# Attention phase: shift-row transfer reissued from the scalar queue, and the V projection repositioned in the TensorE turn

A Trainium2 kernel in raw Bass, reviewed for correctness before it was run.

## The reference

~~~python
import numpy as np
import jax
import jax.numpy as jnp
def _softmax(x, axis=-1):
    return jax.nn.softmax(x, axis=axis)
def _gelu(x):
    return jax.nn.gelu(x, approximate=True)
def _silu(x):
    return jax.nn.silu(x)
def _sigmoid(x):
    return jax.nn.sigmoid(x)
def _layernorm(x, axis=-1, eps=1e-05):
    m = jnp.mean(x, axis=axis, keepdims=True)
    v = jnp.var(x, axis=axis, keepdims=True)
    return (x - m) / jnp.sqrt(v + eps)
def _scatter_add(tgt, idx, src, axis=0):
    return tgt.at[idx].add(src)
def _segment_sum(src, seg, n):
    return jax.ops.segment_sum(src, seg, n)
kernel_name = 'mk_xattn_ffn_d2_seqx_r4_d2b562'
def setup_inputs(seed: int=0):
    np.random.seed(seed)
    _w = jnp.asarray
    def _rec_inputs():
        import jax
        import jax.numpy as jnp
        _rk = jax.random.key(seed)
        x = -0.0002928 + 1 * jax.random.normal(jax.random.fold_in(_rk, 1), (16, 128, 256), jnp.float32)
        _lenS = 128 - jax.random.randint(jax.random.fold_in(_rk, 7), (16,), 0, max(1, 128 // 4) + 1, jnp.int32)
        _lenS2 = 128 - jax.random.randint(jax.random.fold_in(_rk, 8), (16,), 0, max(1, 128 // 4) + 1, jnp.int32)
        _ctx_1024P = jax.random.normal(jax.random.fold_in(_rk, 11), (16, 16, 256), jnp.float32)
        _ctx_1024c = jax.random.dirichlet(jax.random.fold_in(_rk, 511), 0.3 * jnp.ones((16,), jnp.float32), (16, 128))
        _ctx_1024t = jnp.einsum('bsk,bkd->bsd', _ctx_1024c, _ctx_1024P)
        _ctx_1024t = _ctx_1024t * jax.lax.rsqrt(jnp.mean(jnp.square(_ctx_1024t)) + 1e-12) * 0.953939
        ctx_1024 = -1.39393e-06 + 0.999914 * (_ctx_1024t + 0.3 * jax.random.normal(jax.random.fold_in(_rk, 611), (16, 128, 256), jnp.float32))
        return (x, ctx_1024)
    x, ctx_1024 = _rec_inputs()
    def _L0_xattn_setup():
        import jax, jax.numpy as jnp
        import numpy as np
        NUM_HEADS = 16
        def _split_heads(x, h):
            B, S, D = x.shape
            return x.reshape(B, S, h, D // h).transpose(0, 2, 1, 3)
        key = jax.random.key(seed)
        ks = jax.random.split(key, 7)
        B, S, D = (2, 512, 256)
        scale = 1.0 / np.sqrt(D)
        return {'queries': jax.random.normal(ks[0], (B, S, D), jnp.float32), 'keys': jax.random.normal(ks[1], (B, S, D), jnp.float32), 'values': jax.random.normal(ks[2], (B, S, D), jnp.float32), 'Wq': jax.random.normal(ks[3], (D, D), jnp.float32) * scale, 'Wk': jax.random.normal(ks[4], (D, D), jnp.float32) * scale, 'Wv': jax.random.normal(ks[5], (D, D), jnp.float32) * scale, 'Wo': jax.random.normal(ks[6], (D, D), jnp.float32) * scale}
    _L0_xattn_all = _L0_xattn_setup()
    _L0_xattn_in = {k: v for k, v in _L0_xattn_all.items() if k in ('Wq', 'Wk', 'Wv', 'Wo')}
    del _L0_xattn_all
    def _L0_ffn_setup():
        import jax, jax.numpy as jnp
        import numpy as np
        LN_EPS = 1e-05
        def layernorm(x, g, b):
            mu = jnp.mean(x, axis=-1, keepdims=True)
            var = jnp.mean((x - mu) ** 2, axis=-1, keepdims=True)
            return (x - mu) * jax.lax.rsqrt(var + LN_EPS) * g + b
        def act_quant_fake(x):
            scale = 127.0 / jnp.clip(jnp.max(jnp.abs(x), axis=-1, keepdims=True), 1e-05)
            return jnp.clip(jnp.round(x * scale), -128.0, 127.0) / scale
        def weight_quant_fake(w):
            scale = 1.0 / jnp.clip(jnp.mean(jnp.abs(w)), 1e-05)
            return jnp.clip(jnp.round(w * scale), -1.0, 1.0) / scale
        def bitlinear(x, w, b):
            dqx = act_quant_fake(x)
            dqw = weight_quant_fake(w)
            return jnp.einsum('btd,hd->bth', dqx, dqw) + b
        key = jax.random.key(seed)
        ks = jax.random.split(key, 5)
        B, T, D, H = (8, 1024, 256, 1024)
        return {'x': jax.random.normal(ks[0], (B, T, D), dtype=jnp.float32), 'ln1_g': jnp.ones((D,), jnp.float32), 'ln1_b': jnp.zeros((D,), jnp.float32), 'w1': jax.random.normal(ks[1], (H, D), dtype=jnp.float32) * (1.0 / np.sqrt(D)), 'b1': jax.random.normal(ks[2], (H,), dtype=jnp.float32) * 0.02, 'ln2_g': jnp.ones((H,), jnp.float32), 'ln2_b': jnp.zeros((H,), jnp.float32), 'w2': jax.random.normal(ks[3], (D, H), dtype=jnp.float32) * (1.0 / np.sqrt(H)), 'b2': jax.random.normal(ks[4], (D,), jnp.float32) * 0.02}
    _L0_ffn_all = _L0_ffn_setup()
    _L0_ffn_in = {k: v for k, v in _L0_ffn_all.items() if k in ('ln1_g', 'ln1_b', 'w1', 'b1', 'ln2_g', 'ln2_b', 'w2', 'b2')}
    del _L0_ffn_all
    def _L1_xattn_setup():
        import jax, jax.numpy as jnp
        import numpy as np
        B, S, DIM, NH = (2, 512, 256, 8)
        DH = DIM // NH
        GATE_SOFT_CAP = 15.0
        BACKEND_EPS = 5e-05
        NORM_EPS = 1e-06
        def _mlstm_parallel(q, k, v, i_pre, f_pre):
            log_fg = jax.nn.log_sigmoid(f_pre)
            lf_cs = jnp.cumsum(log_fg, axis=-1)
            lf = jnp.concatenate([jnp.zeros_like(lf_cs[..., :1]), lf_cs], axis=-1)
            log_d = lf[..., 1:, None] - lf[..., None, 1:] + i_pre[..., None, :]
            t_idx = jnp.arange(q.shape[2])
            mask = t_idx[:, None] >= t_idx[None, :]
            log_d = jnp.where(mask, log_d, -jnp.inf)
            m = jnp.max(log_d, axis=-1, keepdims=True)
            d_mat = jnp.exp(log_d - m)
            scores = jnp.einsum('bhtd,bhsd->bhts', q, k) * (1.0 / np.sqrt(DH))
            s_mat = scores * d_mat
            denom = jnp.maximum(jnp.abs(jnp.sum(s_mat, axis=-1, keepdims=True)), jnp.exp(-m)) + BACKEND_EPS
            return jnp.einsum('bhts,bhsd->bhtd', s_mat, v) / denom
        key = jax.random.key(seed)
        kq, kk, kv, kw = jax.random.split(key, 4)
        q = jax.random.normal(kq, (B, S, DIM), dtype=jnp.float32)
        k = jax.random.normal(kk, (B, S, DIM), dtype=jnp.float32)
        v = jax.random.normal(kv, (B, S, DIM), dtype=jnp.float32)
        ifgate_w = 0.02 * jax.random.normal(kw, (2 * NH, 3 * DIM), dtype=jnp.float32)
        ifgate_b = jnp.concatenate([jnp.full((NH,), -10.0, dtype=jnp.float32), jnp.linspace(3.0, 6.0, NH, dtype=jnp.float32)])
        outnorm_w = jnp.zeros((DIM,), dtype=jnp.float32)
        return {'q': q, 'k': k, 'v': v, 'ifgate_w': ifgate_w, 'ifgate_b': ifgate_b, 'outnorm_w': outnorm_w}
    _L1_xattn_all = _L1_xattn_setup()
    _L1_xattn_in = {k: v for k, v in _L1_xattn_all.items() if k in ('ifgate_w', 'ifgate_b', 'outnorm_w')}
    del _L1_xattn_all
    def _L1_ffn_setup():
        import jax, jax.numpy as jnp
        import numpy as np
        key = jax.random.key(seed)
        ks = jax.random.split(key, 5)
        B, S, D_in, D_out, E, R = (4, 256, 256, 256, 8, 16)
        x = jax.random.normal(ks[0], (B, S, D_in), dtype=jnp.float32)
        weight = jax.random.normal(ks[1], (D_out, D_in), dtype=jnp.float32) / np.sqrt(D_in)
        gate_w = jax.random.normal(ks[2], (E, D_in), dtype=jnp.float32) / np.sqrt(D_in)
        lora_U = jax.random.normal(ks[3], (E, R, D_in), dtype=jnp.float32) / np.sqrt(D_in)
        lora_V = jax.random.normal(ks[4], (E, D_out, R), dtype=jnp.float32) / np.sqrt(R)
        return {'x': x, 'weight': weight, 'gate_w': gate_w, 'lora_U': lora_U, 'lora_V': lora_V}
    _L1_ffn_all = _L1_ffn_setup()
    _L1_ffn_in = {k: v for k, v in _L1_ffn_all.items() if k in ('weight', 'gate_w', 'lora_U', 'lora_V')}
    del _L1_ffn_all
    return {'x': x, 'ctx_1024': ctx_1024, 'L0_xattn_Wq': _L0_xattn_in['Wq'], 'L0_xattn_Wk': _L0_xattn_in['Wk'], 'L0_xattn_Wv': _L0_xattn_in['Wv'], 'L0_xattn_Wo': _L0_xattn_in['Wo'], 'L0_ffn_ln1_g': _L0_ffn_in['ln1_g'], 'L0_ffn_ln1_b': _L0_ffn_in['ln1_b'], 'L0_ffn_w1': _L0_ffn_in['w1'], 'L0_ffn_b1': _L0_ffn_in['b1'], 'L0_ffn_ln2_g': _L0_ffn_in['ln2_g'], 'L0_ffn_ln2_b': _L0_ffn_in['ln2_b'], 'L0_ffn_w2': _L0_ffn_in['w2'], 'L0_ffn_b2': _L0_ffn_in['b2'], 'L1_xattn_ifgate_w': _L1_xattn_in['ifgate_w'], 'L1_xattn_ifgate_b': _L1_xattn_in['ifgate_b'], 'L1_xattn_outnorm_w': _L1_xattn_in['outnorm_w'], 'L1_ffn_weight': _L1_ffn_in['weight'], 'L1_ffn_gate_w': _L1_ffn_in['gate_w'], 'L1_ffn_lora_U': _L1_ffn_in['lora_U'], 'L1_ffn_lora_V': _L1_ffn_in['lora_V']}
def reference(x, ctx_1024, L0_xattn_Wq, L0_xattn_Wk, L0_xattn_Wv, L0_xattn_Wo, L0_ffn_ln1_g, L0_ffn_ln1_b, L0_ffn_w1, L0_ffn_b1, L0_ffn_ln2_g, L0_ffn_ln2_b, L0_ffn_w2, L0_ffn_b2, L1_xattn_ifgate_w, L1_xattn_ifgate_b, L1_xattn_outnorm_w, L1_ffn_weight, L1_ffn_gate_w, L1_ffn_lora_U, L1_ffn_lora_V):
    import jax
    import jax.numpy as jnp
    def _L0_xattn_ref(queries, keys, values, Wq, Wk, Wv, Wo):
        import jax, jax.numpy as jnp
        import numpy as np
        NUM_HEADS = 16
        def _split_heads(x, h):
            B, S, D = x.shape
            return x.reshape(B, S, h, D // h).transpose(0, 2, 1, 3)
        h = NUM_HEADS
        q = _split_heads(queries @ Wq, h)
        k = _split_heads(keys @ Wk, h)
        v = _split_heads(values @ Wv, h)
        dh = q.shape[-1]
        scores = jnp.einsum('bhqd,bhkd->bhqk', q, k) / jnp.sqrt(jnp.float32(dh))
        attn = jax.nn.softmax(scores, axis=-1)
        y = jnp.einsum('bhqk,bhkd->bhqd', attn, v)
        B, _, S, _ = y.shape
        y = y.transpose(0, 2, 1, 3).reshape(B, S, h * dh)
        return y @ Wo
    def _L0_ffn_ref(x, ln1_g, ln1_b, w1, b1, ln2_g, ln2_b, w2, b2):
        import jax, jax.numpy as jnp
        import numpy as np
        LN_EPS = 1e-05
        def layernorm(x, g, b):
            mu = jnp.mean(x, axis=-1, keepdims=True)
            var = jnp.mean((x - mu) ** 2, axis=-1, keepdims=True)
            return (x - mu) * jax.lax.rsqrt(var + LN_EPS) * g + b
        def act_quant_fake(x):
            scale = 127.0 / jnp.clip(jnp.max(jnp.abs(x), axis=-1, keepdims=True), 1e-05)
            return jnp.clip(jnp.round(x * scale), -128.0, 127.0) / scale
        def weight_quant_fake(w):
            scale = 1.0 / jnp.clip(jnp.mean(jnp.abs(w)), 1e-05)
            return jnp.clip(jnp.round(w * scale), -1.0, 1.0) / scale
        def bitlinear(x, w, b):
            dqx = act_quant_fake(x)
            dqw = weight_quant_fake(w)
            return jnp.einsum('btd,hd->bth', dqx, dqw) + b
        h = layernorm(x, ln1_g, ln1_b)
        h = bitlinear(h, w1, b1)
        h = jax.nn.gelu(h, approximate=False)
        h = layernorm(h, ln2_g, ln2_b)
        h = bitlinear(h, w2, b2)
        return h
    def _L1_xattn_ref(q, k, v, ifgate_w, ifgate_b, outnorm_w):
        import jax, jax.numpy as jnp
        import numpy as np
        B, S, DIM, NH = (2, 512, 256, 8)
        DH = DIM // NH
        GATE_SOFT_CAP = 15.0
        BACKEND_EPS = 5e-05
        NORM_EPS = 1e-06
        def _mlstm_parallel(q, k, v, i_pre, f_pre):
            log_fg = jax.nn.log_sigmoid(f_pre)
            lf_cs = jnp.cumsum(log_fg, axis=-1)
            lf = jnp.concatenate([jnp.zeros_like(lf_cs[..., :1]), lf_cs], axis=-1)
            log_d = lf[..., 1:, None] - lf[..., None, 1:] + i_pre[..., None, :]
            t_idx = jnp.arange(q.shape[2])
            mask = t_idx[:, None] >= t_idx[None, :]
            log_d = jnp.where(mask, log_d, -jnp.inf)
            m = jnp.max(log_d, axis=-1, keepdims=True)
            d_mat = jnp.exp(log_d - m)
            scores = jnp.einsum('bhtd,bhsd->bhts', q, k) * (1.0 / np.sqrt(DH))
            s_mat = scores * d_mat
            denom = jnp.maximum(jnp.abs(jnp.sum(s_mat, axis=-1, keepdims=True)), jnp.exp(-m)) + BACKEND_EPS
            return jnp.einsum('bhts,bhsd->bhtd', s_mat, v) / denom
        b, s, dim = q.shape
        gate_in = jnp.concatenate([q, k, v], axis=-1)
        pre = gate_in @ ifgate_w.T + ifgate_b
        pre = GATE_SOFT_CAP * jnp.tanh(pre / GATE_SOFT_CAP)
        i_pre = pre[..., :NH].transpose(0, 2, 1)
        f_pre = pre[..., NH:].transpose(0, 2, 1)
        qh = q.reshape(b, s, NH, DH).transpose(0, 2, 1, 3)
        kh = k.reshape(b, s, NH, DH).transpose(0, 2, 1, 3)
        vh = v.reshape(b, s, NH, DH).transpose(0, 2, 1, 3)
        h = _mlstm_parallel(qh, kh, vh, i_pre, f_pre)
        rrms = jax.lax.rsqrt(jnp.mean(h * h, axis=-1, keepdims=True) + NORM_EPS)
        gain = (1.0 + outnorm_w).reshape(1, NH, 1, DH)
        h = h * rrms * gain
        return h.transpose(0, 2, 1, 3).reshape(b, s, dim)
    def _L1_ffn_ref(x, weight, gate_w, lora_U, lora_V):
        import jax, jax.numpy as jnp
        import numpy as np
        scaling = 1.0 / lora_U.shape[1]
        B, S, D_in = x.shape
        xt = x.reshape(-1, D_in)
        gate = jax.nn.softmax(xt @ gate_w.T, axis=-1)
        base = xt @ weight.T
        t = jnp.einsum('nh,erh->ner', xt, lora_U)
        lora = jnp.einsum('ne,eor,ner->no', gate, lora_V, t)
        out = base + scaling * lora
        return out.reshape(B, S, -1)
    x = x + _L0_xattn_ref(_layernorm(x, axis=-1), ctx_1024, ctx_1024, L0_xattn_Wq, L0_xattn_Wk, L0_xattn_Wv, L0_xattn_Wo)
    x = x + _L0_ffn_ref(_layernorm(x, axis=-1), L0_ffn_ln1_g, L0_ffn_ln1_b, L0_ffn_w1, L0_ffn_b1, L0_ffn_ln2_g, L0_ffn_ln2_b, L0_ffn_w2, L0_ffn_b2)
    x = x + _L1_xattn_ref(_layernorm(x, axis=-1), ctx_1024, ctx_1024, L1_xattn_ifgate_w, L1_xattn_ifgate_b, L1_xattn_outnorm_w)
    x = x + _L1_ffn_ref(_layernorm(x, axis=-1), L1_ffn_weight, L1_ffn_gate_w, L1_ffn_lora_U, L1_ffn_lora_V)
    return x
_drawn_inputs = setup_inputs
def setup_inputs(seed=0):
    import zlib
    import numpy as np
    out = dict(_drawn_inputs(seed))
    spreads = {'L0_ffn_ln1_g': (1.0, 0.2),
     'L0_ffn_ln1_b': (0.0, 0.1),
     'L0_ffn_ln2_g': (1.0, 0.2),
     'L0_ffn_ln2_b': (0.0, 0.1),
     'L1_xattn_outnorm_w': (0.0, 0.1)}
    factors = {'L0_ffn_b1': 2.799,
     'L0_ffn_b2': 3.796,
     'L1_ffn_gate_w': 5.731,
     'L1_ffn_lora_U': 3.982,
     'L1_ffn_lora_V': 3.971}
    for name, (base, spread) in spreads.items():
        noise = np.random.default_rng([zlib.crc32(name.encode()), seed]).standard_normal(out[name].shape)
        drawn = base * np.exp(spread * noise) if base else spread * noise
        out[name] = jnp.asarray(drawn.astype(out[name].dtype))
    for name, factor in factors.items():
        out[name] = (out[name] * factor).astype(out[name].dtype)
    return out
~~~

## The kernel before

This version passed the check below.

Parts that the change does not touch are left out, as marked.

~~~python
from contextlib import ExitStack
import concourse.bass as bass
from concourse import mybir
F32 = mybir.dt.float32
BF16 = mybir.dt.bfloat16
ALU = mybir.AluOpType
ACT = mybir.ActivationFunctionType
AX_X = mybir.AxisListType.X
NB, S, D = 16, 128, 256
KC = D // 128
H0, DH0 = 16, 16
H1, DH1 = 8, 32
F = 1024
FC = F // 128
E, R = 8, 16
ER = E * R
NM = D + ER + E
EPS = 1e-5
MAGIC = 12582912.0
PARTS = 3
STACK = 6 * DH0
LOADED = 7 * 16
STORED = 2 * 16
GP = 2
NG = NB // GP
# ... lines 26 to 56 left out
def build(nc, A):
    ctx = ExitStack()
    with ctx:
        def sb(name, shape, dt=F32):
            return ctx.enter_context(nc.sbuf_tensor(name, shape, dt))
        def sem(name):
            return ctx.enter_context(nc.semaphore(name))
        scr_q = nc.dram_tensor("scr_q", [NG, PARTS, GP, 128, KC * S], BF16, kind="Internal").ap()
        scr_k = nc.dram_tensor("scr_k", [NG, PARTS, GP, 128, KC * S], BF16, kind="Internal").ap()
        X = sb("X", [128, NB, D])
        CTXT = sb("CTXT", [128, KC, NB * S])
        QT = sb("QT", [128, KC, NB * S])
        wqk = sb("wqk", [128, KC, 2 * D]); wvo = sb("wvo", [128, KC, 2 * D])
        wq, wk = wqk[:, :, 0:D], wqk[:, :, D:2 * D]
        wv, wo = wvo[:, :, 0:D], wvo[:, :, D:2 * D]
        w1f = sb("w1f", [128, KC, F]); w2f = sb("w2f", [128, FC, D])
        w1q = sb("w1q", [128, KC, F], BF16); w2q = sb("w2q", [128, FC, D], BF16)
# ... lines 74 to 96 left out
        flatq = QT[:].rearrange("p c t -> p (c t)").bitcast(BF16).rearrange("p (n h t) -> p n h t", n=4, h=H0)
        qst = [sb(f"qst{i}", [128, H0, S], BF16)[:] for i in range(2)] + [flatq[:, i] for i in range(2)]
        kst = [sb(f"kst{i}", [128, H0, S], BF16)[:] for i in range(2)] + [flatq[:, 2 + i] for i in range(2)]
        cTb = [sb(f"cTb{i}", [128, KC, S]) for i in range(4)]
        vx = [sb(f"vx{i}", [128, H0, 32]) for i in range(2)]
        pT = sb("pT", [128, 4, 512])
        negm = sb("negm", [128, H0], BF16)
        negmT = [sb(f"negmT{i}", [H0, S], BF16) for i in range(2)]
        yT = sb("yT", [128, 512]); rl = sb("rl", [128, H0])
        yb = sb("yb", [128, D]); yT2 = sb("yT2", [128, KC, S])
        PS = ctx.enter_context(nc.psum_tensor("PS", [128, 8, 512], F32))
# ... lines 108 to 119 left out
        a_ld = [sem(f"a_stacks_loaded{i}") for i in range(4)]
        a_row = [sem(f"a_shift_row_written{i}") for i in range(2)]
        a_s1 = sem("a_scores_for_max"); a_mx = sem("a_max_taken"); a_nt = sem("a_max_transposed")
        a_n = sem("a_maxT_ready"); a_s2 = sem("a_scores_shifted"); a_e = sem("a_exp_ready")
        a_pv = sem("a_pv_done"); a_vm = sem("a_v_projected"); a_v = sem("a_v_ready")
        a_yT = sem("a_yT_ready"); a_t4 = sem("a_y_transposed"); a_rl = sem("a_recip_chain")
        a_y = sem("a_y_ready"); a_t2 = sem("a_y_transposed_back"); a_yT2 = sem("a_y_columns_ready")
# ... lines 127 to 131 left out
        hb = 2 * [pT[:, 2 * i:2 * i + 2, :].rearrange("p a n -> p (a n)") for i in range(2)]
        gl = 2 * [qst[i].rearrange("p h t -> p (h t)").bitcast(F32) for i in range(2)]
        n2 = 2 * [kst[i].rearrange("p h t -> p (h t)").bitcast(F32) for i in range(2)]
        flat2 = w2f[:].rearrange("p c n -> p (c n)")
# ... lines 136 to 147 left out
        PRET = w1f[:].rearrange("p c n -> p (c n)")[0:2 * H1, :]
# ... lines 149 to 167 left out
        APARTS = sb("APARTS", [128, 4, S], BF16); MPARTS = sb("MPARTS", [128, 4, S], BF16)
# ... lines 169 to 185 left out
        c_t4 = sem("c_y_transposed"); c_ch = sem("c_norm_chain"); c_ch2 = sem("c_scale_chain")
        c_ms = sem("c_meansq_ready"); c_sq = sem("c_squares_ready"); c_y = sem("c_y_ready"); c_yg = sem("c_gained_ready")
        c_rr = sem("c_rrms_ready"); c_x = sem("c_x_updated"); c_hd = sem("c_heads_ready")
        nd = sb("nd", [128, D]); xT = sb("xT", [128, KC, S])
        smd = sb("smd", [128, 16])
        eD = sb("eD", [128, E])
        esum = sb("esum", [128, 1])
        gt = sb("gt", [128, ER]); gtT = sb("gtT", [ER, S]); ngm = sb("ngm", [128, 1])
        outb = [rest[i][:, 0:D] for i in range(2)]
        d_c1 = sem("d_ln_chain"); d_w = sem("d_variance_ready"); d_r = sem("d_rstd_ready")
        d_n = sem("d_ln_ready"); d_t = sem("d_ln_transposed"); d_xT = sem("d_xT_ready")
        d_m = sem("d_products_done"); d_mx = sem("d_gate_max_ready"); d_e = sem("d_gate_exp_ready")
        d_c2 = sem("d_gate_chain"); d_g = sem("d_gated_ready"); d_gt = sem("d_gated_transposed")
        d_gT = sem("d_gatedT_ready"); d_l = sem("d_lora_done"); d_o = sem("d_out_ready")
        d_st = [sem(f"d_stored{i}") for i in range(2)]
        block = ctx.enter_context(nc.Block())
        @block.sync
        def _(sp):
            def load_group(g):
                if g >= 4:
                    sp.wait_ge(p_ln, g - 3)
                    sp.wait_ge(p_k, g - 3)
                rows_g, cols_g = slice(g * GP, (g + 1) * GP), slice(g * GP * S, (g + 1) * GP * S)
                sp.dma_start(X[:, rows_g, :], x_v[:, rows_g, :]).then_inc(p_x[g % 4], 16)
                sp.dma_start(CTXT[:, :, cols_g], ctxT_v[:, :, cols_g]).then_inc(p_x[g % 4], 16)
            def load_weights(part):
                if part == 0:
                    sp.dma_start(w1f[:], chunks(A["w1T"])).then_inc(s_w12, 16)
                elif part == 1:
                    sp.dma_start(w2f[:], chunks(A["w2T"])).then_inc(s_w12, 16)
                elif part == 2:
                    sp.dma_start(rows[:], A["rows"].partition_broadcast(128)).then_inc(s_w, 16)
                else:
                    sp.dma_start(wg[:], chunks(A["wg"])).then_inc(s_w, 16)
                    sp.dma_start(wd[:], chunks(A["wd"])).then_inc(s_w, 16)
                    sp.dma_start(wlv[:], A["loraV"]).then_inc(s_w, 16)
            def store_parts(g):
                sp.wait_ge(p_low, g + 1)
                sp.wait_ge(p_parts, g + 1)
                for buf, scr in ((qpart, scr_q), (kpart, scr_k)):
                    sp.dma_start(scr[g].rearrange("n j p x -> p (n j) x"),
                                 buf[g % 2][:].rearrange("p n j x -> p (n j) x")).then_inc(p_stored[g % 2], 16)
            def load_stacks(at):
                done(sp, a_s2, at, -3, 4)
                done(sp, a_vm, at, -3)
                s = a_ld[at.slot]
                if isinstance(at.b, int):
                    g = at.b // GP
                    sp.wait_ge(p_stored[g % 2], (g // 2 + 1) * STORED)
                q, k = qst[at.slot], kst[at.slot]
                qd, kd = [scr[at.used * 2 + at.slot // 2, :, at.slot % 2].rearrange("n (i h) x -> n i (h x)", i=DH0)
                          for scr in (scr_q, scr_k)]
                for dst, src in ((q[0:48], qd[0:1].to_broadcast([3, DH0, H0 * S])), (k[0:48], kd),
                                 (q[48:80], qd[1:2].to_broadcast([2, DH0, H0 * S])), (k[48:80], kd[0:2]),
                                 (q[80:96], qd[2]), (k[80:96], kd[0])):
                    sp.dma_start(dst.rearrange("p h t -> p (h t)"), src).then_inc(s, 16)
                sp.dma_start(cTb[at.slot][:], ctxT_v[:, :, bass.ds(at.b * S, S)]).then_inc(s, 16)
            load_group(0)
            sp.dma_start(wqk[:], chunks(A["wqk"])).then_inc(s_wqk, 16)
            for g in range(1, 4):
                load_group(g)
            for g in range(NG):
                if g + 4 < NG:
                    load_group(g + 4)
                if g == NG - 5:
                    sp.dma_start(wvo[:], chunks(A["wvo"])).then_inc(s_wvo, 16)
                store_parts(g)
                if NG - 5 <= g < NG - 1:
                    load_stacks(Turn(g - NG + 5, g - NG + 5, 0))
            def write_shift_row(at):
                sp.wait_ge(a_n, at.b + 1)
                sp.dma_start(qst[at.slot][STACK:STACK + 1], negmT[at.slot % 2][:]).then_inc(a_row[at.slot % 2], 16)
            def turn_a(f, _b, c):
                if f and not (isinstance(f.b, int) and f.b < 4):
                    if not isinstance(f.b, int) and f.slot == 0:
                        for i in range(2):
                            sp.wait_ge(p_stored[i], NG // 2 * STORED)
                    load_stacks(f)
                if c:
                    write_shift_row(c)
                if f and isinstance(f.b, int) and 2 <= f.b < 6:
                    load_weights(f.b - 2)
            pipeline(sp, NB, 4, 3, turn_a, head=8)
            sp.wait_ge(c_z, 1)
            def load_c(at):
                done(sp, c_s, at, -1, 2)
                done(sp, c_pv, at, -1)
                s = c_ld[at.slot % 2]
                for h in range(4):
                    sp.dma_start(kBD[at.slot % 2][32 * h:32 * h + 32, h],
                                 ctxT_v[32 * h:32 * h + 32, :, bass.ds(at.b * S, S)]).then_inc(s, 16)
                sp.dma_start(vx2[at.slot % 2][:, :, 0:DH1],
                             A["ctx"][at.b].rearrange("t (h e) -> t h e", h=H1)).then_inc(s, 16)
            def store_out(at):
                sp.wait_ge(d_o, at.b + 1)
                sp.dma_start(A["out"][at.b], outb[at.slot % 2]).then_inc(d_st[at.slot % 2], 16)
            def turn_cd(a, _b, _c, _d, stored):
                if a:
                    load_c(a)
                if stored:
                    store_out(stored)
            pipeline(sp, NB, 4, 5, turn_cd)
            for i in range(2):
                sp.wait_ge(d_st[i], 16 * NB // 2)
        @block.gpsimd
        def _(pool):
            n = [0]
            def step(ins):
                n[0] += 1
                ins.then_inc(s_cc, 1)
                pool.wait_ge(s_cc, n[0])
            gp = nc.gpsimd
            step(gp.memset(mhalf[:], -0.5))
            step(gp.memset(identf[:], 0.0))
            step(gp.affine_select(out=identf[:], in_=identf[:], compare_op=ALU.not_equal, fill=1.0, base=0,
                                  pattern=[[-1, 128]], channel_multiplier=1))
            gp.memset(junk[:, 0:2], 0.0).then_inc(s_const, 1)
            pool.wait_ge(s_const, 1)
            def turn_p(f, _ln, _b):
                if f:
                    pool.wait_ge(p_ve, f.b + 1)
                    done(pool, p_ln, f, -1)
                    gp.tensor_tensor(rs[f.slot % 2][:], ve[f.slot % 2][:], mhalf[:, 0:GP], ALU.pow).then_inc(p_rs, 1)
            pipeline(pool, NG, 4, 3, turn_p)
            pool.wait_ge(p_rs, NG)
            for i in range(2):
                step(gp.memset(kst[i][STACK:STACK + 1], 1.0))
                step(gp.memset(kst[i + 2][STACK:STACK + 1], 1.0))
                step(gp.memset(vx[i][:, :, DH0:32], 0.0))
                step(gp.memset(vx[i][:, :, DH0:DH0 + 1], 1.0))
            step(gp.memset(onesf[:], 1.0))
            step(gp.tensor_copy(identb[:], identf[:]))
            gp.memset(junk[:, 0:2], 0.0).then_inc(s_const, 1)
            pool.wait_ge(s_const, 2)
            step(gp.affine_select(out=upper[:], in_=onesf[:], compare_op=ALU.is_ge, fill=0.0, base=0,
                                  pattern=[[1, 128]], channel_multiplier=-1))
            step(gp.memset(maskb[:], 0.0))
            step(gp.affine_select(out=maskb[:], in_=maskb[:], compare_op=ALU.is_ge, fill=-30000.0, base=0,
                                  pattern=[[1, 128]], channel_multiplier=-1))
            step(gp.memset(sel[:], 0.0))
            for k in range(PARTS):
                step(gp.tensor_copy(sel[:, k, :, k, :], identf[:].rearrange("p (b h) -> p b h", b=NB)))
            step(gp.memset(rowsel[:], 0.0))
            for k in range(4):
                v = rowsel[:].rearrange("p (b h) -> p b h", b=4)
                step(gp.affine_select(out=v, in_=v, compare_op=ALU.not_equal, fill=1.0, base=-8 * k,
                                      pattern=[[-32, 4], [-1, H1]], channel_multiplier=1))
            for i in range(2):
                step(gp.memset(vx2[i][:, :, DH1:64], 1.0))
# ... lines 335 to 375 left out
        def _(dve):
# ... lines 377 to 441 left out
            def sum_weights():
                dve.wait_ge(s_w, 16 * 4)
                wlink(v.tensor_scalar(gain, gain, 1.0, None, ALU.add))
                wlink(v.tensor_tensor(wg[:, KC:2 * KC, :], wg[:, KC:2 * KC, :], wg[:, 2 * KC:3 * KC, :], ALU.add))
            def turn_a(f, b, c):
                def take_max(hg):
                    dve.wait_ge(a_s1, f.b * 4 + hg + 1)
# ... lines 449 to 462 left out
                if f:
# ... lines 464 to 468 left out
                    if not (isinstance(f.b, int) and f.b < 2):
                        dve.wait_ge(a_row[f.slot % 2], (f.used * 2 + f.slot // 2) * 16)
                    v.tensor_copy(negmT[f.slot % 2][:], PS[0:H0, 6, 0:64].bitcast(BF16)).then_inc(a_n, 1)
                if c and isinstance(c.b, int) and 3 <= c.b < 6:
                    ternary_step(c.b - 3)
# ... lines 474 to 477 left out
                if c:
                    dve.wait_ge(a_o, c.b + 1)
                    v.tensor_tensor(X[:, c.b, :], PS[:, 7, 256:512], X[:, c.b, :], ALU.add).then_inc(a_x, 1)
            pipeline(dve, NB, 4, 3, turn_a, head=8, tail=False)
            dve.wait_ge(s_w, 16 * 4)
            q1 = Chain(dve, b_c1, 3)
# ... lines 484 to 571 left out
            for i in range(2):
                turn_a(*peeled(NB + i, NB, 4, 3))
                turn_b(*peeled(i, NB, 4, 8))
            dve.wait_ge(a_x, NB)
# ... lines 576 to 693 left out
                    dve.wait_ge(c_ch, b_abs)
                    b_den = cc.mark(v.tensor_scalar(den[:, :, 0], den[:, :, 1], 5e-5, None, ALU.add))
                    dve.wait_ge(c_ch, b_den)
                    b_inv = cc.mark(v.reciprocal(den[:, :, 1], den[:, :, 0]))
                    dve.wait_ge(c_sq, b.b + 1)
                    b_sum = cc.mark(v.tensor_reduce(ms[:], hsq[:].rearrange("p (h e) -> p h e", h=H1), AX_X, ALU.add))
                    dve.wait_ge(c_ch, b_sum)
                    b_once = cc.mark(v.tensor_tensor(den[:, :, 2], ms[:], den[:, :, 1], ALU.mult))
                    dve.wait_ge(c_ch, b_once)
                    b_twice = cc.mark(v.tensor_tensor(den[:, :, 3], den[:, :, 2], den[:, :, 1], ALU.mult))
                    dve.wait_ge(c_ch, b_twice)
                    v.tensor_scalar(ms[:], den[:, :, 3], 1.0 / DH1, 1e-6, ALU.mult, ALU.add).then_inc(c_ms, 1)
                    cc.end()
            pipeline(dve, NB, 4, 4, turn_cd)
        @block.scalar
        def _(act):
            s = nc.scalar
            def turn_p(_st, f, b):
                def high(n, ready, bank, buf):
                    act.wait_ge(ready, b.b + 1)
                    flat = [buf[b.slot % 2][:, i].rearrange("p j (c t) -> p j c t", c=KC) for i in range(2)]
                    s.activation(flat[0], PS[:, bank + b.slot % 2, :].rearrange("p (c j t) -> p j c t", c=KC, j=GP),
                                 ACT.Copy).then_inc(p_hi, 1)
                    return flat[1]
                def middle(n, mid):
                    act.wait_ge(p_rest, b.b * 2 + n + 1)
                    s.activation(mid, rest[n][:].rearrange("p (j c t) -> p j c t", j=GP, c=KC), ACT.Copy).then_inc(p_mid, 1)
                if b:
                    if not (isinstance(b.b, int) and b.b < 2):
                        act.wait_ge(p_stored[b.slot % 2], (b.used * 2 + b.slot // 2) * STORED)
                    mid_k = high(0, p_k, 4, kpart)
                if f:
                    act.wait_ge(p_tr, f.b + 1)
                    done(act, p_q, f, -1)
                    s.activation(lnT[f.slot % 2][:].rearrange("p c t -> p (c t)"), PS[:, f.slot % 2, :], ACT.Copy).then_inc(p_lnT, 1)
                if b:
                    mid_q = high(1, p_q, 2, qpart)
                    middle(0, mid_k)
                    middle(1, mid_q)
            pipeline(act, NG, 4, 3, turn_p)
            def weight_sum(i):
                act.wait_ge(s_w12, 16 * (i + 1))
                w, q = ((w1f, w1q), (w2f, w2q))[i]
                s.activation(q[:].rearrange("p c n -> p (c n)"), w[:].rearrange("p c n -> p (c n)"), ACT.Abs,
                             accum_out=wabs[:, i:i + 1]).then_inc(s_wsum, 1)
            act.wait_ge(s_const, 2)
            def turn_a(f, b, c):
                def exp(hg):
                    act.wait_ge(a_s2, b.b * 4 + hg + 1)
                    done(act, a_pv, b, -1, 4, hg + 1)
                    s.activation(pT[:, hg, :], PS[:, hg % 2, :], ACT.Exp, scale=float(DH0) ** -0.5).then_inc(a_e, 1)
                if b:
                    exp(0)
                    exp(1)
                    exp(2)
                if c:
                    act.wait_ge(a_t2, c.b + 1)
                    done(act, a_o, c, 0)
                    s.activation(yT2[:].rearrange("p c t -> p (c t)"), PS[:, 7, 0:256], ACT.Copy).then_inc(a_yT2, 1)
                if b:
                    exp(3)
                    act.wait_ge(a_pv, b.b * 4 + 4)
                    done(act, a_t4, b, 0)
                    s.activation(yT[:], PS[:, 5, :], ACT.Copy).then_inc(a_yT, 1)
                if f:
                    act.wait_ge(a_vm, f.b + 1)
                    done(act, a_pv, f, -1, 4)
                    s.activation(vx[f.slot % 2][:, :, 0:DH0], PS[:, 4, 0:256].rearrange("p (h e) -> p h e", h=H0),
                                 ACT.Copy).then_inc(a_v, 1)
                    if isinstance(f.b, int) and f.b in (3, 4):
                        weight_sum(f.b - 3)
            pipeline(act, NB, 4, 3, turn_a, head=8, tail=False)
            def turn_b(_n, a, b, _p, c, d, e, f):
                if b:
                    act.wait_ge(b_hb, b.b + 1)
                    done(act, b_n2, b, -1)
                    s.activation(gl[b.slot], hb[b.slot], ACT.Gelu, accum_out=gsum[b.slot][:]).then_inc(b_gl, 1)
                if d:
                    act.wait_ge(b_t8, d.b + 1)
                    done(act, b_m2, d, 0)
                    s.activation(h2T[:].rearrange("p c t -> p (c t)"), PS[:, 5:7, :].rearrange("p a n -> p (a n)"),
                                 ACT.Copy, bias=-MAGIC).then_inc(b_h2T, 1)
                if b:
                    act.wait_ge(b_nm, b.b + 1)
                    done(act, b_w2, b, -1)
                    s.activation(junk[:], gl[b.slot], ACT.Square, bias=sm2[b.slot][:, 0:1],
                                 accum_out=gssq[b.slot][:]).then_inc(b_sq, 1)
                if e:
                    act.wait_ge(b_t3, e.b + 1)
                    s.activation(QT[:, :, bass.ds(e.b * S, S)], PS[:, 7, 0:256].rearrange("p (c t) -> p c t", c=KC),
                                 ACT.Copy).then_inc(b_QT, 1)
                if a:
                    act.wait_ge(b_t1, a.b + 1)
                    done(act, b_m1, a, 0)
                    s.activation(hT[:].rearrange("p c t -> p (c t)"), PS[:, 4, 0:256], ACT.Copy, bias=-MAGIC).then_inc(b_hT, 1)
                if c:
                    act.wait_ge(b_s3, c.b + 1)
                    done(act, b_t8, c, 0)
                    s.activation(u2, n2[c.slot], ACT.Copy, scale=sm3[c.slot][:, 3:4], bias=MAGIC).then_inc(b_u2, 1)
                if b:
                    act.wait_ge(b_nb, b.b + 1)
                    done(act, b_u2, b, -1)
                    s.activation(n2[b.slot], gl[b.slot], ACT.Identity, scale=sm2[b.slot][:, 3:4],
                                 bias=sm2[b.slot][:, 4:5]).then_inc(b_n2, 1)
            for i in range(2):
                turn_a(*peeled(NB + i, NB, 4, 3))
                turn_b(*peeled(i, NB, 4, 8))
            pipeline(act, NB, 4, 8, turn_b, head=8, first=2)
            act.wait_ge(g_pre, 1)
            s.activation(th[:], preg[:], ACT.Tanh, scale=1.0 / 15.0).then_inc(g_th, 1)
            act.wait_ge(g_th, 1)
            s.activation(eg[:], th[:, :, H1:2 * H1], ACT.Exp, scale=-15.0).then_inc(g_act, 1)
            act.wait_ge(g, 1)
            s.activation(spg[:], ug[:], ACT.Ln).then_inc(g_act, 1)
            act.wait_ge(g_sel, 1)
            s.activation(APARTS[:], PS[:, 4, :].rearrange("p (g s) -> p g s", g=4), ACT.Copy).then_inc(g_AP, 1)
            act.wait_ge(g_pre, 3)
            s.activation(EM[:].rearrange("p b h -> p (b h)"), Mt[:], ACT.Exp, scale=-1.0).then_inc(g_act, 1)
            def turn_cd(a, b, c, d):
                def exp(n):
                    act.wait_ge(c_arg, a.b * 2 + n + 1)
                    done(act, c_sm, a, -1, 2, n + 1)
                    s.activation(dT[n], PS[:, n, :], ACT.Exp).then_inc(c_d, 1)
                if d:
                    act.wait_ge(d_mx, d.b + 1)
                    s.activation(eD[:], PS[:, 7, D + ER:NM], ACT.Exp, bias=ngm[:], accum_out=esum[:]).then_inc(d_e, 1)
                if b:
                    act.wait_ge(c_pv, b.b + 1)
                    s.activation(yTc[:], PS[:, 4, :], ACT.Copy).then_inc(c_yT, 1)
                if a:
                    exp(0)
                    exp(1)
                if d:
                    act.wait_ge(d_gt, d.b + 1)
                    s.activation(gtT[:], PS[:, 6, 256:384], ACT.Copy).then_inc(d_gT, 1)
                if b:
                    act.wait_ge(c_t4, b.b + 1)
                    done(act, c_yg, b, 0)
                    done(act, c_ms, b, 0)
# ... lines 833 to 837 left out
                    act.wait_ge(d_t, c.b + 1)
                    s.activation(xT[:].rearrange("p c t -> p (c t)"), PS[:, 6, 0:256], ACT.Copy).then_inc(d_xT, 1)
            pipeline(act, NB, 4, 4, turn_cd)
        @block.tensor
        def _(pe):
            t = nc.tensor
            pe.wait_ge(s_const, 1)
            pe.wait_ge(s_wqk, 16)
            def turn_p(_st, f, b):
                def project(w, rhs, bank, s_out):
                    for oc in range(KC):
                        for kc in range(KC):
                            last = t.matmul(PS[:, bank + b.slot % 2, oc * 256:(oc + 1) * 256],
                                            w[:, kc, oc * 128:(oc + 1) * 128], rhs(kc), start=(kc == 0), stop=(kc == KC - 1))
                    last.then_inc(s_out, 1)
                if b:
                    pe.wait_ge(p_x[b.slot], 32 * (b.used + 1))
                    done(pe, p_rest, b, -1, 2)
                    project(wk, lambda kc: CTXT[:, kc, bass.ds(b.b * GP * S, GP * S)], 4, p_k)
                if f:
                    pe.wait_ge(p_ln, f.b + 1)
                    done(pe, p_lnT, f, -1)
                    for i in range(GP):
                        for c in range(KC):
                            last = t.transpose(PS[:, f.slot % 2, c * 256 + i * S:c * 256 + (i + 1) * S],
                                               lnb[f.slot % 2][:, i, c * 128:(c + 1) * 128], identf[:])
                    last.then_inc(p_tr, 1)
                if b:
                    pe.wait_ge(p_lnT, b.b + 1)
                    project(wq, lambda kc: lnT[b.slot % 2][:, kc, :], 2, p_q)
            pipeline(pe, NG, 4, 3, turn_p)
            pe.wait_ge(p_rest, 2 * NG)
            pe.wait_ge(s_const, 2)
            pe.wait_ge(s_wvo, 16)
            def turn_a(f, b, c):
                def shifted(hg):
                    done(pe, a_e, b, 0, 4, hg - 1)
                    for j in range(4):
                        h = 4 * hg + j
                        last = t.matmul(PS[:, hg % 2, j * 128:(j + 1) * 128], kst[b.slot][0:STACK + 1, h, :],
                                        qst[b.slot][0:STACK + 1, h, :], start=True, stop=True)
                    last.then_inc(a_s2, 1)
                def for_max(hg):
                    done(pe, a_mx, f, 0, 4, hg - 1)
                    for j in range(4):
                        h = 4 * hg + j
                        last = t.matmul(PS[:, 2 + hg % 2, j * 128:(j + 1) * 128], qst[f.slot][0:STACK, h, :],
                                        kst[f.slot][0:STACK, h, :], start=True, stop=True)
                    last.then_inc(a_s1, 1)
                def pv(hg):
                    pe.wait_ge(a_e, b.b * 4 + hg + 1)
                    if hg == 0:
                        pe.wait_ge(a_v, b.b + 1)
                        done(pe, a_yT, b, 0)
                    for j in range(4):
                        h = 4 * hg + j
                        last = t.matmul(PS[32 * j:32 * j + 32, 5, hg * 128:(hg + 1) * 128], vx[b.slot % 2][:, h, :],
                                        pT[:, hg, j * 128:(j + 1) * 128], start=True, stop=True)
                    last.then_inc(a_pv, 1)
                if c:
                    pe.wait_ge(a_yT, c.b + 1)
                    done(pe, a_n, c, 2) if f else pe.wait_ge(a_n, NB)
                    for i in range(4):
                        last = t.transpose(PS[:, 6, i * 128:(i + 1) * 128], yT[:, i * 128:(i + 1) * 128], identf[:])
                    last.then_inc(a_t4, 1)
                if f:
                    pe.wait_ge(a_ld[f.slot], LOADED * (f.used + 1))
                    for_max(0)
                    for_max(1)
                if b:
                    pe.wait_ge(a_row[b.slot % 2], 16 * (b.used * 2 + b.slot // 2 + 1))
                    shifted(0)
                    shifted(1)
                if c:
                    pe.wait_ge(a_y, c.b + 1)
                    done(pe, a_x, c, 0)
                    if isinstance(c.b, int) and c.b == 3:
                        pe.wait_ge(s_wsum, 2)
                        t.matmul(PS[:, 7, 0:2], onesf[:], wabs[:], start=True, stop=True).then_inc(s_wtot, 1)
                        pe.wait_ge(s_wq, 1)
                    for i in range(KC):
                        last = t.transpose(PS[:, 7, i * 128:(i + 1) * 128], yb[:, i * 128:(i + 1) * 128], identf[:])
                    last.then_inc(a_t2, 1)
                if b:
                    pv(0)
                if f:
                    for_max(2)
                if b:
                    shifted(2)
                    pv(1)
                if f:
                    for_max(3)
                if b:
                    shifted(3)
                    pv(2)
                if f:
                    pe.wait_ge(a_mx, f.b * 4 + 4)
                    done(pe, a_y, f, -1)
                    t.transpose(PS[0:H0, 6, 0:64].bitcast(BF16), negm[:], identb[:]).then_inc(a_nt, 1)
                if b:
                    pv(3)
                if f:
                    done(pe, a_v, f, 0)
                    for kc in range(KC):
                        last = t.matmul(PS[:, 4, 0:256], cTb[f.slot][:, kc, :], wv[:, kc, :],
                                        start=(kc == 0), stop=(kc == KC - 1))
                    last.then_inc(a_vm, 1)
                if c:
                    pe.wait_ge(a_yT2, c.b + 1)
                    for kc in range(KC):
                        last = t.matmul(PS[:, 7, 256:512], yT2[:, kc, :], wo[:, kc, :],
                                        start=(kc == 0), stop=(kc == KC - 1))
                    last.then_inc(a_o, 1)
            pipeline(pe, NB, 4, 3, turn_a, head=8, tail=False)
            def turn_b(_n, a, b, _p, c, d, e, f):
                if e:
                    pe.wait_ge(b_n3, e.b + 1)
                    done(pe, b_QT, e, 0)
                    for i in range(KC):
                        last = t.transpose(PS[:, 7, i * 128:(i + 1) * 128], n3[:, i * 128:(i + 1) * 128], identf[:])
                    last.then_inc(b_t3, 1)
                if d:
                    if isinstance(d.b, int) and d.b == 0:
                        pe.wait_ge(s_tern, 2)
                        pe.wait_ge(s_wq, 8)
                    pe.wait_ge(b_h2T, d.b + 1)
                    done(pe, b_x, d, 0)
                    for i in range(FC):
                        last = t.matmul(PS[:, 2, 0:256], h2T[:, i, :], w2q[:, i, :], start=(i == 0), stop=(i == FC - 1))
                    last.then_inc(b_m2, 1)
                if a:
                    if isinstance(a.b, int) and a.b == 0:
                        pe.wait_ge(a_v, NB)
                        pe.wait_ge(a_e, 4 * NB)
                        pe.wait_ge(s_tern, 1)
                    pe.wait_ge(b_u1, a.b + 1)
                    done(pe, b_hT, a, 0)
                    for i in range(KC):
                        last = t.transpose(PS[:, 4, i * 128:(i + 1) * 128], u1[:, i * 128:(i + 1) * 128], identf[:])
                    last.then_inc(b_t1, 1)
                    pe.wait_ge(b_hT, a.b + 1)
                    done(pe, b_hb, a, 0)
                    for n in range(2):
                        for kc in range(KC):
                            last = t.matmul(PS[:, n, :], hT[:, kc, :], w1q[:, kc, n * 512:(n + 1) * 512],
                                            start=(kc == 0), stop=(kc == KC - 1))
                    last.then_inc(b_m1, 1)
                if e:
                    pe.wait_ge(b_QT, e.b + 1)
                    done(pe, b_PRE, e, 0)
                    for i in range(2 * KC):
                        src = QT if i < KC else CTXT
                        last = t.matmul(PS[0:2 * H1, 3, 0:S], wg[:, i, :], src[:, i % KC, bass.ds(e.b * S, S)],
                                        start=(i == 0), stop=(i == 2 * KC - 1))
                    last.then_inc(b_pre, 1)
                if c:
                    pe.wait_ge(b_u2, c.b + 1)
                    done(pe, b_h2T, c, 0)
                    for i in range(FC):
                        last = t.transpose(PS[:, 5 + i // 4, (i % 4) * 128:(i % 4 + 1) * 128],
                                           u2[:, i * 128:(i + 1) * 128], identf[:])
                    last.then_inc(b_t8, 1)
            for i in range(2):
                turn_a(*peeled(NB + i, NB, 4, 3))
                turn_b(*peeled(i, NB, 4, 8))
            pe.wait_ge(a_x, NB)
            pipeline(pe, NB, 4, 8, turn_b, head=8, first=2)
            pe.wait_ge(b_PRE, NB)
            for b in range(NB):
                last = t.transpose(PS[:, 0, b * 16:(b + 1) * 16], PRET[:, b * S:(b + 1) * S], identf[0:16, 0:16])
            last.then_inc(g_tp, 1)
            If = Ig[:].rearrange("p b h -> p (b h)"); spf = spg[:].rearrange("p b h -> p (b h)")
            pe.wait_ge(g_pre, 2)
            t.matmul(PS[:, 1, 0:128], If, identf[:], start=True, stop=False)
            t.matmul(PS[:, 1, 0:128], spf, upper[:], start=False, stop=True)
            t.matmul(PS[:, 1, 256:384], upper[:], spf, start=True, stop=True).then_inc(g_pe, 1)
# ... lines 1014 to 1023 left out
            def turn_cd(a, b, c, d):
# ... lines 1025 to 1076 left out
                if c:
                    pe.wait_ge(d_xT, c.b + 1)
                    done(pe, d_o, c, 0)
                    for kc in range(KC):
                        last = t.matmul(PS[:, 7, 0:NM], xT[:, kc, :], wd[:, kc, :], start=(kc == 0), stop=(kc == KC - 1))
                    last.then_inc(d_m, 1)
            pipeline(pe, NB, 4, 4, turn_cd)
def kernel(**inputs):
# ... lines 1085 to 1090 left out
    def by_dim(w):
        return w.reshape(D, 2, 8, DH0).transpose(0, 1, 3, 2).reshape(D, D)
    wv = a["L0_xattn_Wv"].reshape(D, 2, 8, DH0).transpose(0, 2, 1, 3).reshape(D, D)
    wo = a["L0_xattn_Wo"].reshape(2, 8, DH0, D).transpose(1, 0, 2, 3).reshape(D, D)
    lora_u = a["L1_ffn_lora_U"].reshape(ER, D)
    arrays = {
        "x": a["x"], "ctx": a["ctx_1024"], "ctxT": t2(a["ctx_1024"].reshape(NB * S, D)),
        "wqk": np.concatenate([by_dim(a["L0_xattn_Wq"]), by_dim(a["L0_xattn_Wk"])], axis=1),
        "wvo": np.concatenate([wv, wo], axis=1),
        "w1T": t2(a["L0_ffn_w1"]), "w2T": t2(a["L0_ffn_w2"]), "wg": t2(a["L1_xattn_ifgate_w"]),
        "rows": np.concatenate([a["L0_ffn_ln1_g"], a["L0_ffn_ln1_b"], a["L0_ffn_b2"], a["L1_xattn_outnorm_w"],
# ... lines 1102 to 1107 left out
    aps = {k: nc.dram_tensor("in_" + k, v.shape, mybir.dt.from_np(v.dtype), kind="ExternalInput").ap() for k, v in arrays.items()}
    aps["out"] = nc.dram_tensor("out", [NB, S, D], F32, kind="ExternalOutput").ap()
# ... lines 1110 to 1112 left out
~~~

## The change

The softmax shift row (the transposed negative maxima) is copied into partition 96 of the query stack by a small DMA. That DMA moves from the sync queue, where it sat among the stack loads, to the scalar queue, which issues it in the turn that produces the row. The V projection moves up in the TensorE turn, right after the first two score groups. ScalarE can then evacuate V early, and TensorE has work to do while the shift row of the previous batch is in flight.

~~~diff
--- before.py
+++ after.py
@@ -251,19 +251,14 @@
                     sp.dma_start(wvo[:], chunks(A["wvo"])).then_inc(s_wvo, 16)
                 store_parts(g)
                 if NG - 5 <= g < NG - 1:
                     load_stacks(Turn(g - NG + 5, g - NG + 5, 0))
-            def write_shift_row(at):
-                sp.wait_ge(a_n, at.b + 1)
-                sp.dma_start(qst[at.slot][STACK:STACK + 1], negmT[at.slot % 2][:]).then_inc(a_row[at.slot % 2], 16)
-            def turn_a(f, _b, c):
+            def turn_a(f, _b, _c):
                 if f and not (isinstance(f.b, int) and f.b < 4):
                     if not isinstance(f.b, int) and f.slot == 0:
                         for i in range(2):
                             sp.wait_ge(p_stored[i], NG // 2 * STORED)
                     load_stacks(f)
-                if c:
-                    write_shift_row(c)
                 if f and isinstance(f.b, int) and 2 <= f.b < 6:
                     load_weights(f.b - 2)
             pipeline(sp, NB, 4, 3, turn_a, head=8)
             sp.wait_ge(c_z, 1)
@@ -759,8 +754,10 @@
                     act.wait_ge(a_vm, f.b + 1)
                     done(act, a_pv, f, -1, 4)
                     s.activation(vx[f.slot % 2][:, :, 0:DH0], PS[:, 4, 0:256].rearrange("p (h e) -> p h e", h=H0),
                                  ACT.Copy).then_inc(a_v, 1)
+                    act.wait_ge(a_n, f.b + 1)
+                    act.dma_start(qst[f.slot][STACK:STACK + 1], negmT[f.slot % 2][:]).then_inc(a_row[f.slot % 2], 16)
                     if isinstance(f.b, int) and f.b in (3, 4):
                         weight_sum(f.b - 3)
             pipeline(act, NB, 4, 3, turn_a, head=8, tail=False)
             def turn_b(_n, a, b, _p, c, d, e, f):
@@ -903,8 +900,13 @@
                 if f:
                     pe.wait_ge(a_ld[f.slot], LOADED * (f.used + 1))
                     for_max(0)
                     for_max(1)
+                    done(pe, a_v, f, 0)
+                    for kc in range(KC):
+                        last = t.matmul(PS[:, 4, 0:256], cTb[f.slot][:, kc, :], wv[:, kc, :],
+                                        start=(kc == 0), stop=(kc == KC - 1))
+                    last.then_inc(a_vm, 1)
                 if b:
                     pe.wait_ge(a_row[b.slot % 2], 16 * (b.used * 2 + b.slot // 2 + 1))
                     shifted(0)
                     shifted(1)
@@ -935,14 +937,8 @@
                     done(pe, a_y, f, -1)
                     t.transpose(PS[0:H0, 6, 0:64].bitcast(BF16), negm[:], identb[:]).then_inc(a_nt, 1)
                 if b:
                     pv(3)
-                if f:
-                    done(pe, a_v, f, 0)
-                    for kc in range(KC):
-                        last = t.matmul(PS[:, 4, 0:256], cTb[f.slot][:, kc, :], wv[:, kc, :],
-                                        start=(kc == 0), stop=(kc == KC - 1))
-                    last.then_inc(a_vm, 1)
                 if c:
                     pe.wait_ge(a_yT2, c.b + 1)
                     for kc in range(KC):
                         last = t.matmul(PS[:, 7, 256:512], yT2[:, kc, :], wo[:, kc, :],
~~~

## The check

The check is the build for the chip, then a run in the instruction-level simulator with its race detector on. The run must end, and the outputs must be finite and agree with the reference within bounds. The ways it can end:

A. it passes
B. a data race: two accesses to the same memory (SBUF, PSUM or DRAM) that nothing orders, a PSUM bank conflict among them
C. a semaphore race: a wait that different increments can meet, or an increment or clear that is not ordered with a wait and can change what the wait sees
D. deadlock or hang: instructions wait on each other for ever, whether the build finds the cycle, the simulator stops, or the run times out
E. NaN or inf turns up in an output or on the way
F. wrong values: finite, but they differ from the reference by more than the check allows
G. a read of memory that was never written or still holds another tile's data, or an access out of bounds
H. the build refuses the kernel: no space, an operand or instruction that the hardware rules do not allow, or a check of the builder such as low-precision accumulation
I. the chip stops the program with an error

## The review, before the run

Notation: in turn i, f = i, b = i-1 and c = i-2. From its uses, `done(e, s, at, k, n, m)` reads as "s has reached (at.b+k)*n+m".

**Shift row, write to read.** DVE writes `negmT[f.slot % 2]` and raises `a_n`. ScalarE waits `a_n >= f.b + 1` and issues the DMA. In turn i+1 PE waits `a_row[b.slot % 2] >= 16 * (b.used * 2 + b.slot // 2 + 1)` before `shifted(0)`. Batch 5 has slot 1, used 1, so PE waits for 48: the third increment on the odd semaphore, after batches 1 and 3. Counts match over all 16 batches. Every f turn, 0 to 15, lies in ScalarE's head or loop, so `tail=False` loses no row.

**Shift row, reuse.** DVE overwrites `negmT` for batch b only after `a_row` reports batch b-2, so two increments on one parity are never in flight together. Row 96 of a `qst` slot was last read by `shifted` of batch b-4, in PE turn b-3. The new write follows `a_n` of batch b, which follows `a_nt` in PE turn b. `load_stacks` writes partitions 0 to 95 only, so the SP and ACT queues never touch the same bytes.

**Deadlock.** ScalarE now blocks on `a_n` at the end of turn i.
- The DVE copy needs `a_nt` of PE turn i. PE issues it before `pv(3)`, and ScalarE has already waited for `pv(3)` through `a_pv >= b.b * 4 + 4`.
- That DVE copy precedes DVE's `a_o` wait in the same turn.
- PE's moved `done(pe, a_v, f, 0)` needs `a_v >= i`, from ScalarE turn i-1. ScalarE reaches that copy from PE turn i-1 work alone.
- PE's `a_row` wait in turn i needs ScalarE turn i-1, hence DVE turn i-1. No edge points forward.
- `weight_sum` runs at ScalarE turns 3 and 4, after the row DMA. PE wants `s_wsum` in turn 5.

**V projection.** `cTb` is the seventh load in `LOADED = 7 * 16`, already waited before `for_max(0)`; `wv` is covered by `s_wvo`. Among the phase-A code shown, bank 4 is used only by this group and ScalarE's copy, ordered by `a_vm` and `a_v`. At turn 0 the bank is free because PE waited `p_rest >= 2 * NG`. In phase B, PE waits `a_v >= NB` before it reuses bank 4. The two-matmul group stays contiguous, with start on kc 0, so no other group clears its written bits.

**Earlier `a_vm`.** It no longer comes after `pv(3)` in the PE turn. `load_stacks` waits on `a_s2` separately for `qst` and `kst`, and uses `a_vm` only for `cTb`. ScalarE guards `vx` with `a_pv`. Neither relied on the old position.

**SP without its `a_n` waits.** This deserves the least trust.
- `load_weights(0)` and `load_weights(1)` now follow the prologue with no wait between them. `store_parts(7)` has already waited `p_low` and `p_parts` at 8, so the prologue arithmetic is complete before `w1f` is overwritten. The old `a_n >= 1` wait said nothing about the last stores.
- Both loads raise `s_w12`, and ScalarE waits for 16 and then 32. They may now be in flight together, and the Trainium skill's DMA page warns about sharing one semaphore that way. The old `a_n >= 2` wait did not depend on the first load landing either. The ordering relation is therefore unchanged: one queue, same issue order, and that version passed. A detector sensitive to timing could still differ.
- Before phase C, SP still waits `c_z`. Pool zeroes `kBD` before that, so the ordering carries over. `vx2` is memset by Pool during phase A and so cannot share memory with live phase-A data.

**Shapes and numerics.** The DMA operands are the same as before. SP and ACT are both hardware descriptor queues and the copy neither casts nor accumulates. No arithmetic changes.

Chances: A 88%, B 4%, C 3%, D 3%, E 0.3%, F 0.7%, G 0.5%, H 0.4%, I 0.1%.

Forecast: A

## The result

The version failed with a semaphore race.

~~~text
SemaphoreRace: Activation (I-3063) waits for semaphore $103 ffn_weights_loaded >= 16, which can be met by SP (I-142) (incremented it to 16) and also by SP (I-143) (incremented it to 32): on hardware the wait may pass after either.
~~~

## The repair

A later version passed the same check. Against the failing version:

~~~diff
--- before.py
+++ after.py
@@ -100,19 +100,19 @@
         cTb = [sb(f"cTb{i}", [128, KC, S]) for i in range(4)]
         vx = [sb(f"vx{i}", [128, H0, 32]) for i in range(2)]
         pT = sb("pT", [128, 4, 512])
         negm = sb("negm", [128, H0], BF16)
         negmT = [sb(f"negmT{i}", [H0, S], BF16) for i in range(2)]
         yT = sb("yT", [128, 512]); rl = sb("rl", [128, H0])
         yb = sb("yb", [128, D]); yT2 = sb("yT2", [128, KC, S])
         PS = ctx.enter_context(nc.psum_tensor("PS", [128, 8, 512], F32))
         s_wqk = sem("qk_weights_loaded"); s_w = sem("other_weights_loaded")
-        s_wvo = sem("vo_weights_loaded"); s_w12 = sem("ffn_weights_loaded")
+        s_wvo = sem("vo_weights_loaded"); s_w12 = [sem(f"ffn_weights_loaded{i}") for i in range(2)]
         s_const = sem("constants_ready"); s_cc = sem("constants_chain")
         s_wq = sem("ternary_chain")
         s_wsum = sem("weight_sums_ready"); s_wtot = sem("weight_totals_ready")
         s_tern = sem("ternary_ready")
         p_x = [sem(f"p_x_loaded{i}") for i in range(4)]
         p_st = sem("p_stats_chain"); p_ve = sem("p_variance_ready"); p_rs = sem("p_rstd_ready")
         p_ln = sem("p_ln_ready"); p_tr = sem("p_ln_transposed"); p_lnT = sem("p_lnT_ready")
         p_q = sem("p_q_projected"); p_k = sem("p_k_projected"); p_hi = sem("p_hi_ready")
         p_rest = sem("p_rest_ready"); p_mid = sem("p_mid_ready"); p_parts = sem("p_parts_ready"); p_low = sem("p_lo_k_ready")
@@ -204,21 +204,21 @@
             def load_group(g):
                 if g >= 4:
                     sp.wait_ge(p_ln, g - 3)
                     sp.wait_ge(p_k, g - 3)
                 rows_g, cols_g = slice(g * GP, (g + 1) * GP), slice(g * GP * S, (g + 1) * GP * S)
                 sp.dma_start(X[:, rows_g, :], x_v[:, rows_g, :]).then_inc(p_x[g % 4], 16)
                 sp.dma_start(CTXT[:, :, cols_g], ctxT_v[:, :, cols_g]).then_inc(p_x[g % 4], 16)
             def load_weights(part):
                 if part == 0:
-                    sp.dma_start(w1f[:], chunks(A["w1T"])).then_inc(s_w12, 16)
+                    sp.dma_start(w1f[:], chunks(A["w1T"])).then_inc(s_w12[0], 16)
                 elif part == 1:
-                    sp.dma_start(w2f[:], chunks(A["w2T"])).then_inc(s_w12, 16)
+                    sp.dma_start(w2f[:], chunks(A["w2T"])).then_inc(s_w12[1], 16)
                 elif part == 2:
                     sp.dma_start(rows[:], A["rows"].partition_broadcast(128)).then_inc(s_w, 16)
                 else:
                     sp.dma_start(wg[:], chunks(A["wg"])).then_inc(s_w, 16)
                     sp.dma_start(wd[:], chunks(A["wd"])).then_inc(s_w, 16)
                     sp.dma_start(wlv[:], A["loraV"]).then_inc(s_w, 16)
             def store_parts(g):
                 sp.wait_ge(p_low, g + 1)
                 sp.wait_ge(p_parts, g + 1)
@@ -721,19 +721,19 @@
                     act.wait_ge(p_tr, f.b + 1)
                     done(act, p_q, f, -1)
                     s.activation(lnT[f.slot % 2][:].rearrange("p c t -> p (c t)"), PS[:, f.slot % 2, :], ACT.Copy).then_inc(p_lnT, 1)
                 if b:
                     mid_q = high(1, p_q, 2, qpart)
                     middle(0, mid_k)
                     middle(1, mid_q)
             pipeline(act, NG, 4, 3, turn_p)
             def weight_sum(i):
-                act.wait_ge(s_w12, 16 * (i + 1))
+                act.wait_ge(s_w12[i], 16)
                 w, q = ((w1f, w1q), (w2f, w2q))[i]
                 s.activation(q[:].rearrange("p c n -> p (c n)"), w[:].rearrange("p c n -> p (c n)"), ACT.Abs,
                              accum_out=wabs[:, i:i + 1]).then_inc(s_wsum, 1)
             act.wait_ge(s_const, 2)
             def turn_a(f, b, c):
                 def exp(hg):
                     act.wait_ge(a_s2, b.b * 4 + hg + 1)
                     done(act, a_pv, b, -1, 4, hg + 1)
                     s.activation(pT[:, hg, :], PS[:, hg % 2, :], ACT.Exp, scale=float(DH0) ** -0.5).then_inc(a_e, 1)
~~~

## Why

The fault is one semaphore counting two DMAs, with a wait that needs only the first of them. `load_weights(0)` issues `sp.dma_start(w1f[:], chunks(A["w1T"])).then_inc(s_w12, 16)`, and `load_weights(1)` loads `w2f` with the same `then_inc(s_w12, 16)`. On ScalarE, `weight_sum(0)` executes `act.wait_ge(s_w12, 16 * (i + 1))`, which is a wait for 16. That is the wait in the message, on `ffn_weights_loaded`.

The change put the two loads back to back. SP's `turn_a` calls `load_weights(f.b - 2)` in the turns with f.b from 2 to 5, and calls `load_stacks` only from f.b = 4 on (the first four batches' stacks are loaded before these turns). With `write_shift_row` gone, SP does nothing between `load_weights(0)` at f.b = 2 and `load_weights(1)` at f.b = 3. The message numbers the two incrementers I-142 and I-143.

Both loads can therefore be in flight at once. The Trainium skill's page "DMA: Bandwidth & Descriptors" says that a DMA's 16 is the sum of per-engine increments, and that issue order on one queue does not fix completion order. For example, 10 increments from the `w1f` load and 6 from the `w2f` load make 16 while part of `w1f` is still missing. The waits for 32 in `weight_sum(1)` and for `16 * 4` on `s_w` do not have this fault, because each needs every increment its semaphore gets.

In the version before, SP's turn 2 issued row 0 and then the `w1f` load. Turn 3 waited `a_n >= 2` and issued row 1 before the `w2f` load. The value 2 came late:
- PE's turn 1 waits on `a_row` for row 0 before `shifted(0)`.
- PE raises `a_nt` for batch 1 only after the remaining score groups and `pv(0)` to `pv(2)` of that turn.
- DVE copies the row and raises `a_n` after that.

So the `w1f` load, issued right behind row 0, had most of an attention turn to land before the `w2f` load was issued. Nothing in that chain waits on `s_w12`, and the DMAs it does rest on, row 0 among them, were issued ahead of the `w1f` load, so it did not order the `w2f` load after the landing of the `w1f` load.

The repair gives each load its own semaphore: `s_w12 = [sem(f"ffn_weights_loaded{i}") for i in range(2)]`. The loads raise `s_w12[0]` and `s_w12[1]`, and the wait becomes `act.wait_ge(s_w12[i], 16)`. Each semaphore now receives exactly 16, so its wait is met only when its own load has fully landed. This is a cure: it needs no timing between the two loads, which may still overlap. All the changed lines of the repair belong to it. The shift-row DMA stays on the scalar queue and the V projection stays in its new place, and with both of them the later version passed.

The checker's exact rule is not shown. No run above shows when either load landed in the earlier version. Whether `w1f` was ever read incomplete in the failing run is not shown either.

## On a chip

The fault can do harm on a chip: the Trainium skill's page "DMA: Bandwidth & Descriptors" reports stale partitions on trn2 when two DMAs in flight shared a semaphore. Here `weight_sum(0)` could sum absolute values over a partly loaded `w1f` and give a wrong weight scale. By the code, ScalarE reaches that wait only in turn 3, so both loads may usually have landed by then, and no chip run is shown.

## The review in hindsight

The review found the place, the semaphore and the skill's warning, said the loads "may now be in flight together", and still gave C 3%. The step that went wrong is "The ordering relation is therefore unchanged: one queue, same issue order, and that version passed."

It assumed that an earlier pass vouched for the pair, and that the same queue and issue order counted for something. Queue order does not order completion. The earlier pass covered a program in which `sp.wait_ge(a_n, at.b + 1)` and a row DMA stood between the loads.

Following `a_n >= 2` back would have shown that it did not order the two loads. It hung on row 0 landing, through PE's `a_row` wait in turn 1, and on most of that turn's work, while the `w1f` load sat directly behind row 0. That wait gave spacing in time only, and spacing alone does not order the loads.

With both loads possibly still in flight at the wait, the arithmetic was enough to show the hazard. A wait for 16 on a semaphore that receives 32 from two overlapping DMAs can be met by a mixture of both, and the review had both numbers written down.

## What to carry to other kernels

When a wait or a transfer is taken out of a DMA-issuing queue, list the DMAs that become neighbours and check whether any two raise the same semaphore. A wait on such a semaphore that asks for less than the total of every DMA that may be in flight on it can pass on a mixture of their increments; give a load that is waited for alone its own semaphore. A pass of the earlier version does not show that a shared semaphore is still ordered once a wait or a transfer has been taken out of the queue, since the order may have rested on it.
